# Cross-attention with residual, then a top-two mixture-of-experts layer with token dispatch

A Trainium2 kernel in Tile, and a series of changes to it. Each change is traced through the code, then its result is given.

The input is 64 sequences of 128 tokens with 256 features, and there are eight experts of hidden width 512. Sixteen groups of four sequences go through attention in one software-pipelined loop over `j`, with float32r high and low halves on TensorE, while the generator `dispatch` routes the previous group and scatters each token row, with its gates and token number, into its expert's region of the DRAM tensor `slots`. Blocks of 384 slots are then fetched, sent through one expert's two layers by the generator `experts`, and added into `out` by an accumulating scatter. Plan "A" lists whole blocks known before the last two groups are placed, plan "B" lists the rest, and `prefill` writes empty rows behind each expert's slots so that a partly filled block reads zero gates. Tile orders the accesses to `slots` in the order in which they are traced, except between the DMAs that `declare_no_dep` names.

## The inputs

The reference program's inputs, by name, type and shape:

~~~text
x: float32 [64, 128, 256]
ctx_768: float32 [64, 128, 192]
L0_xattn_w_q: float32 [256, 1024]
L0_xattn_w_k: float32 [192, 1024]
L0_xattn_w_v: float32 [192, 1024]
L0_xattn_w_o: float32 [1024, 256]
L0_xattn_b_o: float32 [256]
L0_ffn_gate: float32 [256, 8]
L0_ffn_W1: float32 [8, 256, 512]
L0_ffn_b1: float32 [8, 512]
L0_ffn_W2: float32 [8, 512, 256]
L0_ffn_b2: float32 [8, 256]
~~~

## The kernel

This version passes the check below.

~~~python
from contextlib import ExitStack
import concourse.bass as bass
import concourse.tile as tile
from concourse import mybir
from concourse.bass import ts
from concourse.masks import make_identity
from concourse._compat import with_exitstack
F32 = mybir.dt.float32
FR = mybir.dt.float32r
BF = mybir.dt.bfloat16
I32 = mybir.dt.int32
AF = mybir.ActivationFunctionType
ALU = mybir.AluOpType
AX = mybir.AxisListType
PSUM = bass.MemoryType.PSUM
TB = 384
class Side:
    PAUSE = "pause"
    def __init__(self, pieces):
        self.pieces, self.stage, self.waits, self.done = pieces, None, False, False
    def step(self):
        got = next(self.pieces, None)
        self.waits = got == self.PAUSE
        if got is None:
            self.done = True
        elif isinstance(got, str) and not self.waits:
            self.stage = got
        return got
    def spare(self):
        if self.done or self.stage is not None or self.waits:
            return 0
        got = self.step()
        return got if isinstance(got, float) else 0
    def finish(self):
        while not self.done and self.stage is None:
            self.step()
    def run(self, stage):
        self.finish()
        assert self.stage == stage, (self.stage, stage)
        self.stage = None
        self.step()
@with_exitstack
def xattn_moe_kernel(
    ctx: ExitStack,
    tc: tile.TileContext,
    x: bass.AP,
    context: bass.AP,
    w_q: bass.AP,
    w_k: bass.AP,
    w_v: bass.AP,
    w_o: bass.AP,
    b_o: bass.AP,
    gate: bass.AP,
    W1: bass.AP,
    b1: bass.AP,
    W2: bass.AP,
    b2: bass.AP,
    out: bass.AP,
):
    nc = tc.nc
    P = 128
    B, S, D = x.shape
    C = context.shape[2]
    INNER = w_q.shape[1]
    DH = 64
    E, _, H = W1.shape
    G = 4
    NG = B // G
    T = G * S
    ND = D // P
    CB = C - P
    NI = INNER // P
    NH = H // P
    SCALE = DH ** -0.5
    EPS = 1e-5
    NTOK = B * S
    AHEAD = T + TB
    REG = NTOK - T + AHEAD
    NB = (2 * NTOK + E * (TB - 1)) // TB
    NBU = 2 * NTOK // TB + E // 2
    NBA = 7
    NT = TB // P
    assert NB % 2 == NBU % 2 and AHEAD % P == 0
    RW = D + E + 1
    TOK = D + E
    keep = ctx.enter_context(tc.tile_pool(name="keep", bufs=1))
    slots = nc.dram_tensor("slots", (E * REG + TB, RW), F32, kind="Internal").ap()
    ident = keep.tile([P, P], F32, name="ident")
    make_identity(nc, ident)
    b1T = keep.tile([P, NH, E], F32, name="b1T")
    free = keep.tile([P, E], F32, name="free")
    for e in range(E):
        nc.gpsimd.memset(free[:, e : e + 1], float(e * REG))
    empty = keep.tile([P, NT, RW], F32, name="empty")
    nc.gpsimd.memset(empty, 0.0)
    def empties():
        emptyi = keep.tile([P, NT], I32, name="emptyi")
        nc.gpsimd.iota(emptyi, pattern=[[P, NT]], base=NTOK, channel_multiplier=1)
        nc.vector.tensor_copy(empty[:, :, TOK], emptyi)
        nc.sync.dma_start(out=slots[E * REG :].rearrange("(i p) d -> p i d", p=P), in_=empty)
        nc.sync.dma_start(out=out[NTOK:].rearrange("(i p) d -> p i d", p=P), in_=empty[:, :, 0:D])
    small = ctx.enter_context(tc.tile_pool(name="small", bufs=2))
    rows = ctx.enter_context(tc.tile_pool(name="rows", bufs=1))
    order = keep.tile([P, G, E], F32, name="order")
    for e in range(E):
        nc.gpsimd.memset(order[:, :, e : e + 1], float(E - e))
    ones = keep.tile([P, P], BF, name="ones")
    nc.vector.memset(ones, 1.0)
    tri = keep.tile([P, P], BF, name="tri")
    nc.gpsimd.affine_select(
        out=tri, in_=ones, pattern=[[1, P]], compare_op=ALU.is_gt, fill=0.0, base=0, channel_multiplier=-1
    )
    toki = rows.tile([P, NG * G], I32, tag="nT", name="toki")
    nc.gpsimd.iota(toki, pattern=[[P, NG * G]], base=0, channel_multiplier=1)
    tok = keep.tile([P, NG * G], F32, name="tok")
    nc.vector.tensor_copy(tok, toki)
    half = keep.tile([P, G], F32, name="half")
    nc.gpsimd.memset(half, -0.5)
    QP = P // 4
    wg = keep.tile([P, ND, QP], F32, name="wg")
    nc.gpsimd.memset(wg, 0.0)
    def layernorm(xs, dst, name):
        mv = small.tile([P, G, 2], F32, tag="mv", name=f"mv_{name}")
        st = small.tile([P, G, 6], F32, tag="st", name=f"st_{name}")
        for t in range(G):
            nc.vector.bn_stats(st[:, t], xs[:, t, :])
            yield 0.35
        for t in range(G):
            nc.vector.bn_aggr(mv[:, t, :], st[:, t])
        yield 0.4
        rs = small.tile([P, G], F32, tag="rs", name=f"rs_{name}")
        nc.vector.tensor_scalar(rs, mv[:, :, 1], EPS, None, ALU.add)
        nc.gpsimd.tensor_tensor(rs, rs, half, ALU.pow)
        yield Side.PAUSE
        for t in range(G):
            nc.vector.tensor_scalar(
                dst[:, t, 0:D], xs[:, t, :], mv[:, t, 0:1], rs[:, t : t + 1], ALU.subtract, ALU.mult
            )
            yield 0.35
    def flat(p):
        return p.rearrange("p t s -> p (t s)")
    scaled = []
    def best(g, n, score, hot):
        m = small.tile([P, G], F32, tag="m", name=f"m{n}_{g}")
        nc.vector.tensor_reduce(m, score, AX.X, ALU.max)
        yield 0.23
        key = small.tile([P, G, E], F32, tag="key", name=f"key{n}_{g}")
        nc.vector.tensor_tensor(key, score, m.unsqueeze(2).to_broadcast([P, G, E]), ALU.is_equal)
        yield 0.23
        nc.vector.tensor_tensor(key, key, order, ALU.mult)
        yield 0.23
        km = small.tile([P, G], F32, tag="km", name=f"km{n}_{g}")
        nc.vector.tensor_reduce(km, key, AX.X, ALU.max)
        yield 0.23
        nc.vector.tensor_tensor(hot, key, km.unsqueeze(2).to_broadcast([P, G, E]), ALU.is_equal)
        yield 0.23
    def dispatch(g, xs):
        yield "out"
        nc.scalar.dma_start(
            out=out[g * T : (g + 1) * T].rearrange("(t p) d -> p t d", p=P), in_=xs
        )
        row = rows.tile([P, G, RW], F32, tag="row", name=f"row_{g}")
        yield from layernorm(xs, row, f"f{g}")
        nc.vector.tensor_copy(row[:, :, TOK], tok[:, ts(g, G)])
        yield "normalised"
        nT = rows.tile([P, ND, T], F32, tag="nT", name=f"nT_{g}")
        for c in range(ND):
            pt = ps_tr.tile([P, G, P], F32, tag="tr", name=f"np_{g}_{c}")
            for t in range(G):
                nc.tensor.transpose(pt[:, t, :], row[:, t, ts(c, P)], ident)
            (nc.scalar.copy if c == 0 else nc.vector.tensor_copy)(nT[:, c], flat(pt))
        yield "logits"
        pl = ps_mm.tile([P, T // 2], F32, tag="mm", name=f"pl_{g}")
        for h in range(2):
            for c in range(ND):
                nc.tensor.matmul(
                    pl[ts(2 * h + c, QP)], wg[:, c], nT[:, c, ts(h, T // 2)], start=True, stop=True
                )
        lg = nT[:, 0, 0 : T // 2]
        nc.scalar.copy(lg, pl)
        yield "turned"
        pg = ps_mm.tile([P, 2, P], F32, tag="mm", name=f"pg_{g}")
        for k in range(2):
            nc.tensor.transpose(pg[:, k], lg[:, ts(k, P)], ident)
        yield Side.PAUSE
        raw = small.tile([P, G, E], F32, tag="praw", name=f"praw_{g}")
        pgv = pg.rearrange("p k (h c e) -> p h k e c", h=2, c=ND)
        for h in range(2):
            nc.vector.tensor_reduce(raw[:, ts(h, 2)], pgv[:, h, :, 0:E], AX.X, ALU.add)
        yield 0.23
        m = small.tile([P, G], F32, tag="gm", name=f"gm_{g}")
        nc.vector.tensor_reduce(m, raw, AX.X, ALU.max)
        yield 0.23
        nc.vector.tensor_tensor(raw, raw, m.unsqueeze(2).to_broadcast([P, G, E]), ALU.subtract)
        yield "exp"
        nc.scalar.activation(raw, raw, AF.Exp)
        yield Side.PAUSE
        s = small.tile([P, G], F32, tag="gs", name=f"gs_{g}")
        nc.vector.tensor_reduce(s, raw, AX.X, ALU.add)
        yield 0.23
        nc.vector.reciprocal(s, s)
        yield 0.23
        nc.vector.tensor_tensor(raw, raw, s.unsqueeze(2).to_broadcast([P, G, E]), ALU.mult)
        yield 0.23
        hot1 = small.tile([P, G, E], F32, tag="hot1", name=f"hot1_{g}")
        yield from best(g, 1, raw, hot1)
        rest = small.tile([P, G, E], F32, tag="rest", name=f"rest_{g}")
        nc.vector.scalar_tensor_tensor(rest, hot1, -2.0, raw, ALU.mult, ALU.add)
        yield 0.23
        hot2 = small.tile([P, G, E], F32, tag="hot2", name=f"hot2_{g}")
        yield from best(g, 2, rest, hot2)
        both = small.tile([P, G + 1, E], BF, tag="both", name=f"both_{g}")
        nc.gpsimd.memset(both[:, G], 0.0)
        nc.vector.tensor_tensor(both[:, 0:G], hot1, hot2, ALU.add)
        yield "places"
        pr = ps_mm.tile([P, G + 1, E], F32, tag="mm", name=f"pr_{g}")
        nc.tensor.matmul(pr, tri, both, start=True, stop=False)
        for t in range(1, G + 1):
            last = t == G
            nc.tensor.matmul(pr[:, t:, :], ones, both[:, : G + 1 - t, :], start=False, stop=last)
        yield Side.PAUSE
        slot = small.tile([P, G, E], F32, tag="slot", name=f"slot_{g}")
        nc.vector.tensor_tensor(
            slot, pr[:, 0:G, :], free.unsqueeze(1).to_broadcast([P, G, E]), ALU.add
        )
        nc.vector.tensor_tensor(free, pr[:, G, :], free, ALU.add)
        yield 0.3
        sel = small.tile([P, 2, G], F32, tag="sel", name=f"sel_{g}")
        nc.vector.tensor_tensor(raw, raw, both[:, 0:G], ALU.mult)
        nc.vector.tensor_tensor(hot1, hot1, slot, ALU.mult)
        yield 0.23
        nc.vector.tensor_reduce(s, raw, AX.X, ALU.add)
        nc.vector.tensor_reduce(sel[:, 0], hot1, AX.X, ALU.add)
        yield 0.23
        nc.vector.tensor_scalar(s, s, 1e-12, None, ALU.max)
        nc.vector.tensor_tensor(hot2, hot2, slot, ALU.mult)
        yield 0.23
        nc.vector.reciprocal(s, s)
        nc.vector.tensor_reduce(sel[:, 1], hot2, AX.X, ALU.add)
        yield 0.23
        nc.vector.tensor_tensor(
            row[:, :, D : D + E], raw, s.unsqueeze(2).to_broadcast([P, G, E]), ALU.mult
        )
        idx = small.tile([P, 2, G], I32, tag="idx", name=f"idx_{g}")
        nc.vector.tensor_copy(idx, sel)
        for k in range(2 * G):
            if k % 3 == 0 or g == NG - 1:
                yield "scatter"
            t, n = divmod(k, 2)
            with tc.issue_after(scaled[-1]):
                d = nc.gpsimd.indirect_dma_start(
                    out=slots,
                    out_offset=bass.IndirectOffsetOnAxis(ap=idx[:, n, t : t + 1], axis=0),
                    in_=row[:, t, :],
                    in_offset=None,
                )
            tc.add_to_no_dep_group("dispatch", d.ins)
            tc.declare_no_dep(d.ins, group="dispatch", reason="each token and choice has its own slot")
            if g >= NG - 2:
                tc.add_to_no_dep_group("last", d.ins)
            if g == NG - 2:
                tc.declare_no_dep(d.ins, group="fill", reason="the empty slots are behind this group's")
    ps_mm = ctx.enter_context(tc.tile_pool(name="ps_mm", bufs=4, space=PSUM))
    ps_tr = ctx.enter_context(tc.tile_pool(name="ps_tr", bufs=2, space=PSUM))
    NK = -(-NTOK // TB)
    def numbered(meta, pattern, base, name):
        i = meta.tile([P] + [n for _, n in pattern], I32, tag="numbers", name=f"{name}i")
        nc.gpsimd.iota(i, pattern=pattern, base=base, channel_multiplier=0)
        f = meta.tile([P] + [n for _, n in pattern], F32, name=name)
        nc.vector.tensor_copy(f, i)
        return f
    def schedule(meta, n, count, begin, name):
        blk = numbered(meta, [[1, n], [0, E + 1]], 0, f"blk{name}")
        cum = meta.tile([P, E + 1], F32, name=f"cum{name}")
        nc.vector.memset(cum[:, 0:1], 0.0)
        nc.vector.tensor_copy(cum[:, 1:], count)
        yield 0.3
        for e in range(1, E):
            nc.vector.tensor_tensor(cum[:, e + 1 : e + 2], cum[:, e + 1 : e + 2], cum[:, e : e + 1], ALU.add)
            yield 0.2
        ge = meta.tile([P, n, E + 1], F32, name=f"ge{name}")
        nc.vector.tensor_tensor(ge, blk, cum.unsqueeze(1).to_broadcast([P, n, E + 1]), ALU.is_ge)
        yield 0.3
        hot = meta.tile([P, n, E], F32, name=f"hot{name}")
        nc.vector.tensor_tensor(hot, ge[:, :, 0:E], ge[:, :, 1:], ALU.subtract)
        shift = meta.tile([P, E], F32, name=f"shift{name}")
        nc.vector.scalar_tensor_tensor(shift, cum[:, 0:E], -float(TB), begin, ALU.mult, ALU.add)
        yield 0.3
        first = meta.tile([P, n, E], F32, name=f"first{name}")
        nc.vector.scalar_tensor_tensor(
            first, blk[:, :, 0:E], float(TB), shift.unsqueeze(1).to_broadcast([P, n, E]), ALU.mult, ALU.add
        )
        yield 0.3
        nc.vector.tensor_tensor(first, first, hot, ALU.mult)
        yield 0.3
        nos = meta.tile([P, 2, n], F32, name=f"nos{name}")
        nc.vector.tensor_reduce(nos[:, 0, :], first, AX.X, ALU.add)
        nc.vector.tensor_reduce(nos[:, 1, :], ge[:, :, 1:E], AX.X, ALU.add)
        yield 0.3
        nc.vector.scalar_tensor_tensor(
            nos[:, 0, :], ge[:, :, E], float(E * REG), nos[:, 0, :], ALU.mult, ALU.add
        )
        nosi = meta.tile([P, 2, n], I32, name=f"nosi{name}")
        nc.vector.tensor_copy(nosi, nos)
        plan[name] = hot, nosi
    def multiples(meta, base, op, name):
        lim = numbered(meta, [[REG, E], [TB, NK]], base, f"lim{name}")
        nc.vector.tensor_tensor(lim, lim, free.unsqueeze(2).to_broadcast([P, E, NK]), op)
        count = meta.tile([P, E], F32, name=f"count{name}")
        nc.vector.tensor_reduce(count, lim, AX.X, ALU.add)
        return count
    def full():
        plan["start"] = numbered(keep, [[REG, E]], 0, "start")
        yield Side.PAUSE
        count = multiples(keep, TB, ALU.is_le, "A")
        yield Side.PAUSE
        yield from schedule(keep, NBA, count, plan["start"], "A")
    plan = {}
    def prefill():
        freei = keep.tile([P, E], I32, name="freei")
        nc.vector.tensor_copy(freei, free)
        for e in range(E):
            r = nc.sync.value_load(freei[0:1, e : e + 1], min_val=e * REG, max_val=e * REG + NTOK - T)
            to = slots[bass.ds(r, AHEAD), :].rearrange("(i p) d -> p i d", p=P)
            for i in range(0, AHEAD // P, NT):
                n = min(NT, AHEAD // P - i)
                d = nc.sync.dma_start(out=to[:, i : i + n], in_=empty[:, 0:n])
                tc.add_to_no_dep_group("fill", d.ins)
                tc.declare_no_dep(d.ins, group="fill", reason="each expert has its own region, and each part its slots")
    def rest(meta):
        done = meta.tile([P, E], F32, name="done")
        nc.vector.tensor_reduce(done, plan["A"][0].rearrange("p n e -> p e n"), AX.X, ALU.add)
        count = multiples(meta, 0, ALU.is_lt, "B")
        total = meta.tile([P, 1], F32, name="total")
        nc.vector.tensor_reduce(total, count, AX.X, ALU.add)
        plan["used"] = meta.tile([P, 1], I32, name="used")
        nc.vector.tensor_copy(plan["used"], total)
        nc.vector.tensor_tensor(count, count, done, ALU.subtract)
        begin = meta.tile([P, E], F32, name="begin")
        nc.vector.scalar_tensor_tensor(begin, done, float(TB), plan["start"], ALU.mult, ALU.add)
        for _ in schedule(meta, NB - NBA, count, begin, "B"):
            pass
    def of(b, what):
        hot, nosi = plan["A" if b < NBA else "B"]
        return (hot if what == "hot" else nosi), (b if b < NBA else b - NBA)
    behind = []
    def numbers(b):
        nosi, k = of(b, "nosi")
        r = nc.sync.value_load(nosi[0:1, 0, k : k + 1], min_val=0, max_val=E * REG)
        e = nc.sync.value_load(nosi[0:1, 1, k : k + 1], min_val=0, max_val=E - 1)
        return r, e
    def fetch(b):
        with tc.issue_after(behind[-1]) if behind else ExitStack():
            r, e = numbers(b)
        w1 = wpool.tile([P, ND, H], F32, tag="w1", name=f"w1_{b}")
        nc.sync.dma_start(
            out=w1,
            in_=W1[bass.ds(e, 1)].rearrange("o (c p) h -> p (o c) h", p=P),
        )
        xb = bpool.tile([P, NT, RW], F32, tag="xb", name=f"xb_{b}")
        d = nc.sync.dma_start(out=xb, in_=slots[bass.ds(r, TB), :].rearrange("(p i) d -> p i d", i=NT))
        if b < NBA:
            tc.declare_no_dep(d.ins, group="last", reason="full blocks end before the last groups' slots")
            tc.declare_no_dep(d.ins, group="fill", reason="full blocks end before the empty slots")
        behind.append(d.ins)
        return xb, w1, e
    def fetch_second(b, e):
        w2 = wpool.tile([P, NH, D], F32, tag="w2", name=f"w2_{b}")
        nc.sync.dma_start(
            out=w2,
            in_=W2[bass.ds(e, 1)].rearrange("o (c p) d -> p (o c) d", p=P),
        )
        bb = wpool.tile([P, D], F32, tag="bb", name=f"bb_{b}", bufs=3)
        nc.sync.dma_start(out=bb, in_=b2[bass.ds(e, 1)].rearrange("o d -> (o d)").partition_broadcast(P))
        return w2, bb
    def split(hi, lo, src):
        nc.scalar.copy(hi, src)
        nc.vector.tensor_tensor(lo, src, hi.bitcast(F32), ALU.subtract)
    def prepare_first(b, xb, w1):
        x_hi = bpool.tile([P, ND, TB], FR, tag="x_hi", name=f"bx_hi_{b}")
        x_lo = bpool.tile([P, ND, TB], FR, tag="x_lo", name=f"bx_lo_{b}")
        w_hi = wpool.tile([P, ND, H], FR, tag="w1_hi", name=f"w1_hi_{b}")
        w_lo = wpool.tile([P, ND, H], FR, tag="w1_lo", name=f"w1_lo_{b}")
        bias = bpool.tile([P, NH], F32, tag="bias", name=f"bias_{b}")
        gt = bpool.tile([P, NT], F32, tag="gt", bufs=4, name=f"gt_{b}")
        tk = bpool.tile([P, NT], I32, tag="tk", bufs=4, name=f"tk_{b}")
        def parts():
            for c in range(ND):
                pt = ps_tr.tile([P, TB], F32, tag="tr", name=f"bxp_{b}_{c}")
                for t in range(NT):
                    nc.tensor.transpose(pt[:, ts(t, P)], xb[:, t, ts(c, P)], ident)
                split(x_hi[:, c], x_lo[:, c], pt)
                split(w_hi[:, c], w_lo[:, c], w1[:, c])
                if c == 0:
                    hot, k = of(b, "hot")
                    bs = bpool.tile([P, NH, E], F32, tag="bs", name=f"bs_{b}")
                    nc.vector.tensor_tensor(
                        bs, b1T, hot[:, k].unsqueeze(1).to_broadcast([P, NH, E]), ALU.mult
                    )
                    nc.vector.tensor_reduce(bias, bs, AX.X, ALU.add)
                if c == 1:
                    hot, k = of(b, "hot")
                    gs = bpool.tile([P, NT, E], F32, tag="gs", name=f"gs_{b}")
                    nc.vector.tensor_tensor(
                        gs, xb[:, :, D : D + E], hot[:, k].unsqueeze(1).to_broadcast([P, NT, E]), ALU.mult
                    )
                    nc.vector.tensor_reduce(gt, gs, AX.X, ALU.add)
                    nc.vector.tensor_copy(tk, xb[:, :, TOK])
                yield
        return (x_hi, x_lo, w_hi, w_lo, bias), (gt, tk), parts()
    def prepare_second(b, w2):
        w_hi = wpool.tile([P, NH, D], FR, tag="w2_hi", name=f"w2_hi_{b}")
        w_lo = wpool.tile([P, NH, D], FR, tag="w2_lo", name=f"w2_lo_{b}")
        def parts():
            for c in range(ND):
                half = ts(c, NH // ND)
                split(w_hi[:, half], w_lo[:, half], w2[:, half])
                yield
        return (w_hi, w_lo), parts()
    def first_layer(b, n, x_hi, x_lo, w_hi, w_lo, bias):
        ph = ps_mm.tile([P, TB], F32, tag="mm", name=f"ph_{b}_{n}")
        for c in range(ND):
            terms = [(w_hi, x_hi), (w_hi, x_lo), (w_lo, x_hi)]
            for k, (w, a) in enumerate(terms):
                nc.tensor.matmul(
                    ph, w[:, c, ts(n, P)], a[:, c], start=(c + k == 0), stop=(c == ND - 1 and k == 2)
                )
        h = hp.tile([P, TB], F32, tag="h", name=f"h_{b}_{n}")
        nc.scalar.activation(h, ph, AF.Relu, bias=bias[:, n : n + 1])
        h_hi = hp.tile([P, TB], FR, tag=f"h_hi{n}", name=f"h_hi_{b}_{n}")
        nc.scalar.activation(h_hi, ph, AF.Relu, bias=bias[:, n : n + 1])
        h_lo = hp.tile([P, TB], FR, tag=f"h_lo{n}", name=f"h_lo_{b}_{n}")
        nc.vector.tensor_tensor(h_lo, h, h_hi.bitcast(F32), ALU.subtract)
        return h_hi, h_lo
    def second_layer(b, t, hs, bb, w_hi, w_lo, gt, tk):
        y = bpool.tile([P, D], F32, tag="y", name=f"y_{b}_{t}", bufs=3)
        pool, tag = (ps_y, "y") if t < 2 else (ps_mm, "mm")
        py = pool.tile([P, D], F32, tag=tag, name=f"py_{b}_{t}")
        for n in range(NH):
            h_hi, h_lo = hs[n]
            terms = [(h_hi, w_hi), (h_hi, w_lo), (h_lo, w_hi)]
            for k, (a, w) in enumerate(terms):
                nc.tensor.matmul(
                    py, a[:, ts(t, P)], w[:, n], start=(n + k == 0), stop=(n == NH - 1 and k == 2)
                )
        nc.vector.tensor_tensor(y, py, bb, ALU.add)
        nc.gpsimd.tensor_tensor(y, y, gt[:, t : t + 1].to_broadcast([P, D]), ALU.mult)
        d = nc.gpsimd.indirect_dma_start(
            out=out,
            out_offset=bass.IndirectOffsetOnAxis(ap=tk[:, t : t + 1], axis=0),
            in_=y,
            in_offset=None,
            compute_op=ALU.add,
        )
        tc.add_to_no_dep_group(f"combine{b}", d.ins)
        tc.declare_no_dep(d.ins, group=f"combine{b}", reason="an expert has a token once")
    def experts(begin, end):
        behind.clear()
        got = {b: fetch(b) for b in range(begin, begin + 2)}
        w2, bb = fetch_second(begin, got[begin][2])
        first, gated, parts = prepare_first(begin, *got[begin][:2])
        yield
        for _ in parts:
            yield
        pend = None
        for b in range(begin, end):
            got.pop(b)
            if b + 2 < end:
                got[b + 2] = fetch(b + 2)
            second, parts2 = prepare_second(b, w2)
            if b + 1 < end:
                following, gated2, parts = prepare_first(b + 1, *got[b + 1][:2])
            hs = []
            for n in range(NH):
                hs.append(first_layer(b, n, *first))
                next(parts if n < ND else parts2, None)
                if pend is not None and n > 0:
                    second_layer(pend[0], n - 1, *pend[1:])
                yield
            pend = (b, hs, bb) + second + gated
            if b + 1 < end:
                w2, bb = fetch_second(b + 1, got[b + 1][2])
            first, gated = following, gated2
        for t in range(NT):
            second_layer(pend[0], t, *pend[1:])
    with ExitStack() as ctx1:
        const = ctx1.enter_context(tc.tile_pool(name="const", bufs=1))
        xpool = ctx1.enter_context(tc.tile_pool(name="xpool", bufs=2))
        one = ctx1.enter_context(tc.tile_pool(name="one", bufs=1))
        two = ctx1.enter_context(tc.tile_pool(name="two", bufs=2))
        early = ctx1.enter_context(ExitStack())
        inputs = early.enter_context(tc.tile_pool(name="inputs", bufs=1, side="right"))
        inputs2 = early.enter_context(tc.tile_pool(name="inputs2", bufs=2, side="right"))
        ps_sc = early.enter_context(tc.tile_pool(name="ps_sc", bufs=1, space=PSUM))
        AB = 2
        def load_x(g):
            xs = xpool.tile([P, G, D], F32, tag="x", name=f"x_{g}")
            nc.sync.dma_start(out=xs, in_=x[g * G : (g + 1) * G].rearrange("b p d -> p b d"))
            return xs
        def load_context(g):
            cs = inputs.tile([P, G, 2 * P], F32, tag="ctx", name=f"ctx_{g}")
            src = context[g * G : (g + 1) * G].rearrange("b p d -> p b d")
            nc.sync.dma_start(out=cs[:, :, 0:C], in_=src)
            nc.sync.dma_start(out=cs[:, :, C : C + CB], in_=src[:, :, P:C])
            return cs
        def halves(dst_hi, dst_lo, src, scale=1.0):
            nc.scalar.mul(dst_hi, src, scale)
            nc.vector.scalar_tensor_tensor(dst_lo, src, scale, dst_hi.bitcast(F32), ALU.mult, ALU.subtract)
        def weights(n, parts, scale=1.0):
            hi = inputs.tile([P, 2, INNER], FR, name=f"w{n}_hi")
            lo = inputs.tile([P, 2, INNER], FR, name=f"w{n}_lo")
            def columns():
                for k in range(2):
                    cols = ts(k, INNER // 2)
                    raw = two.tile([P, 2, INNER // 2], F32, tag="at", bufs=AB, name=f"w{n}_{k}")
                    for r, c, src in parts:
                        nc.sync.dma_start(out=raw[r, c], in_=src[:, cols])
                    yield
                    halves(hi[:, :, cols], lo[:, :, cols], raw, scale)
                    yield
            return (hi, lo), columns()
        def query_weights():
            return weights("q", [(slice(0, P), c, w_q[ts(c, P)]) for c in range(ND)], SCALE)
        def context_weights(n, w):
            lower, upper = slice(0, CB), slice(CB, P)
            return weights(n, [(slice(0, P), 0, w[0:P]), (lower, 1, w[P:C]), (upper, 1, w[P:C])])
        def output_weights():
            hi = const.tile([P, NI, D], FR, name="wo_hi")
            lo = const.tile([P, NI, D], FR, name="wo_lo")
            wov = w_o.rearrange("(c p) n -> p c n", p=P)
            for c in range(2):
                raw = two.tile([P, NI // 2, D], F32, tag="at", bufs=AB, name=f"wo_{c}")
                nc.sync.dma_start(out=raw, in_=wov[:, ts(c, NI // 2)])
                halves(hi[:, ts(c, NI // 2)], lo[:, ts(c, NI // 2)], raw)
            return hi, lo
        def first_bias():
            b1r = const.tile([E * NH, P], F32, name="b1r")
            nc.sync.dma_start(out=b1r, in_=b1.rearrange("e (c p) -> (e c) p", p=P))
            b1p = ps_mm.tile([P, E, NH], F32, tag="mm", name="b1p")
            nc.tensor.transpose(b1p.rearrange("p e n -> p (e n)"), b1r, ident[: E * NH, : E * NH])
            nc.vector.tensor_copy(b1T, b1p.rearrange("p e n -> p n e"))
        turned = []
        def context_side(g):
            cs = cin.pop(g)
            pt = ps_tr.tile([P, G, P], F32, tag="tr", name=f"cap_{g}")
            for t in range(G):
                nc.tensor.transpose(pt[:, t, :], cs[:, t, 0:P], ident)
            a_hi = inputs2.tile([P, T], FR, tag="ca_hi", name=f"ca_hi_{g}")
            nc.scalar.copy(a_hi, flat(pt))
            a_lo = inputs2.tile([P, T], FR, tag="ca_lo", name=f"ca_lo_{g}")
            nc.vector.tensor_tensor(a_lo, flat(pt), a_hi.bitcast(F32), ALU.subtract)
            pt = ps_tr.tile([P, G, P], F32, tag="tr", name=f"cbp_{g}")
            for t in range(G):
                nc.tensor.transpose(pt[:, t, :], cs[:, t, P : 2 * P], ident)
            b = inputs2.tile([P, T], FR, tag="cb", name=f"cb_{g}")
            turned.append(nc.scalar.copy(b, flat(pt)).ins)
            nc.vector.tensor_tensor(b[CB:P], flat(pt)[CB:P], b.bitcast(F32)[CB:P], ALU.subtract)
            return a_hi, a_lo, b
        def normalised(g):
            xn = inputs.tile([P, G, D], F32, tag="xn", name=f"xn_{g}")
            return xn, Side(layernorm(xin[g], xn, f"a{g}"))
        def add_bias(g):
            with tc.issue_after(scaled[-1]):
                nc.gpsimd.tensor_tensor(xin[g], xin[g], bo.unsqueeze(1).to_broadcast([P, G, D]), ALU.add)
        def query_side(g, xn):
            hi = inputs.tile([P, ND, T], FR, tag="x_hi", name=f"x_hi_{g}")
            lo = inputs.tile([P, ND, T], FR, tag="x_lo", name=f"x_lo_{g}")
            def parts():
                for c in range(ND):
                    pt = ps_tr.tile([P, G, P], F32, tag="tr", name=f"xp_{g}_{c}")
                    for t in range(G):
                        nc.tensor.transpose(pt[:, t, :], xn[:, t, ts(c, P)], ident)
                    turned.append(nc.scalar.copy(hi[:, c], flat(pt)).ins)
                    nc.vector.tensor_tensor(lo[:, c], flat(pt), hi[:, c].bitcast(F32), ALU.subtract)
                    yield
            return (hi, lo), parts()
        def context_terms(c, w, cols_c, cols_w):
            a_hi, a_lo, b = c
            hi, lo = w
            return [
                (a_hi[:, cols_c], hi[:, 0, cols_w]),
                (a_lo[:, cols_c], hi[:, 0, cols_w]),
                (a_hi[:, cols_c], lo[:, 0, cols_w]),
                (b[:, cols_c], hi[:, 1, cols_w]),
                (b[0:CB, cols_c], lo[0:CB, 1, cols_w]),
            ]
        def values(g, n, t, c):
            u = n * G + t
            v = one.tile([P, 512], F32, tag=f"v{n}{t}", name=f"v_{g}_{n}_{t}")
            pv = ps_mm.tile([P, 512], F32, tag="mm", name=f"pv_{g}_{u}")
            terms = context_terms(c, wv, ts(t, P), ts(n, 512))
            for k, (a, w) in enumerate(terms):
                nc.tensor.matmul(pv, a, w, start=(k == 0), stop=(k == len(terms) - 1))
            if t%2==1:
                nc.vector.tensor_copy(v, pv)
            else:
                nc.scalar.copy(v, pv)
            vs[n, t] = v
        def project_queries(g, i, xT):
            hi, lo = xT
            pq = ps_mm.tile([P, T], F32, tag="mm", name=f"pq_{g}_{i}")
            terms = []
            for k in range(ND):
                terms += [
                    (wq_hi[:, k, ts(i, P)], hi[:, k]),
                    (wq_hi[:, k, ts(i, P)], lo[:, k]),
                    (wq_lo[:, k, ts(i, P)], hi[:, k]),
                ]
            for k, (w, a) in enumerate(terms):
                nc.tensor.matmul(pq, w, a, start=(k == 0), stop=(k == len(terms) - 1))
            q = inputs2.tile([P, 2, T], FR, tag="q", bufs=QB, name=f"q_{g}_{i}")
            nc.scalar.copy(q[:, 0], pq)
            nc.vector.tensor_tensor(q[:, 1], pq, q.bitcast(F32)[:, 0], ALU.subtract)
            qs = []
            for h in range(2):
                qs.append(inputs2.tile([P, T], FR, tag=f"qs{h}", bufs=SB, name=f"qs_{g}_{i}_{h}"))
                for u in range(2):
                    nc.sync.dma_start(out=qs[h].bitcast(F32)[ts(u, DH)], in_=q.bitcast(F32)[ts(h, DH), u])
            return qs
        def project_keys(g, i, c):
            pk = ps_mm.tile([P, T], F32, tag="mm", name=f"pk_{g}_{i}")
            terms = context_terms(c, wk, slice(0, T), ts(i, P))
            for k, (a, w) in enumerate(terms):
                nc.tensor.matmul(pk, w, a, start=(k == 0), stop=(k == len(terms) - 1))
            pkt = pk.rearrange("p (t k) -> p t k", k=S)
            k = inputs2.tile([P, G, 2, S], FR, tag="k", bufs=QB, name=f"k_{g}_{i}")
            nc.scalar.copy(k[:, :, 0], pkt)
            nc.vector.tensor_tensor(k[:, :, 1], pkt, k.bitcast(F32)[:, :, 0], ALU.subtract)
            ks = []
            for h in range(2):
                ks.append(inputs2.tile([P, G, 2, S], FR, tag=f"ks{h}", bufs=SB + 1, name=f"ks_{g}_{i}_{h}"))
                for u in range(2):
                    nc.sync.dma_start(out=ks[h].bitcast(F32)[ts(u, DH)], in_=k.bitcast(F32)[ts(h, DH)])
            return ks
        def scores(g, i, h, qs, ks):
            if h == 0:
                at[g * NI + i] = two.tile([P, 2, G, S], F32, tag="at", bufs=AB, name=f"at_{g}_{i}")
                sums[g * NI + i] = small.tile([P, 2, G], F32, tag="sm", name=f"sm_{g}_{i}")
            a = at[g * NI + i][:, h]
            sc = ps_sc.tile([P, G, 2, S], F32, tag="sc", name=f"sc_{g}_{i}_{h}")
            for t in range(G):
                nc.tensor.matmul(
                    sc[:, t].rearrange("p u k -> p (u k)"),
                    qs[h][:, ts(t, P)],
                    ks[h][:, t].rearrange("p u k -> p (u k)"),
                    start=True,
                    stop=True,
                )
            nc.scalar.copy(a, sc[:, :, 1])
            mx = small.tile([P, G], F32, tag="mx", name=f"mx_{g}_{i}_{h}")
            nc.vector.tensor_tensor(a, sc[:, :, 0], a, ALU.add)
            nc.vector.tensor_reduce(mx, a, AX.X, ALU.max, negate=True)
            return mx
        def weights_of(g, i, h, mx):
            a, sm = at[g * NI + i], sums[g * NI + i]
            for t in range(G):
                nc.scalar.activation(
                    a[:, h, t], a[:, h, t], AF.Exp, bias=mx[:, t : t + 1], accum_out=sm[:, h, t : t + 1]
                )
        def scale(g, i, h):
            a, sm = at[g * NI + i], sums[g * NI + i]
            rc = small.tile([P, G], F32, tag="rc", name=f"rc_{g}_{i}_{h}")
            nc.vector.reciprocal(rc, sm[:, h])
            d = nc.gpsimd.tensor_tensor(a[:, h], a[:, h], rc.unsqueeze(2).to_broadcast([P, G, S]), ALU.mult)
            scaled.append(d.ins)
        def turn(g, i, at):
            aT = []
            for h in range(2):
                pt = ps_tr.tile([P, G, S], F32, tag="tr", name=f"atp_{g}_{i}_{h}")
                for t in range(G):
                    nc.tensor.transpose(pt[:, t, :], at[:, h, t], ident)
                a = two.tile([P, G, S], F32, tag="aT", name=f"aT_{g}_{i}_{h}")
                turned.append(nc.scalar.copy(a, pt).ins)
                aT.append(a)
            return aT
        def mix(g, i, aT):
            col = i * P % 512
            po = ps_mm.tile([P, T], F32, tag="mm", name=f"av_{g}_{i}")
            for t in range(G):
                for h in range(2):
                    nc.tensor.matmul(
                        po[ts(h, DH), ts(t, P)],
                        vs[i * P // 512, t][:, col + h * DH : col + (h + 1) * DH],
                        aT[h][:, t, :],
                        start=True,
                        stop=True,
                    )
            hi = one.tile([P, T], FR, tag=f"o_hi{i % NO}", name=f"o_hi_{g}_{i}")
            nc.scalar.copy(hi, po)
            lo = one.tile([P, T], FR, tag=f"o_lo{i % NO}", name=f"o_lo_{g}_{i}")
            nc.vector.tensor_tensor(lo, po, hi.bitcast(F32), ALU.subtract)
            return hi, lo
        outputs = {}
        NO = 2
        def project(g, t, oT):
            po, first = outputs.get((g, t), (None, 0))
            for i in range(first, len(oT)):
                if i % NO == 0:
                    po = ps_mm.tile([P, D], F32, tag="mm", name=f"po_{g}_{t}_{i}")
                hi, lo = oT[i]
                terms = [(hi, wo_hi), (hi, wo_lo), (lo, wo_hi)]
                for k, (a, w) in enumerate(terms):
                    nc.tensor.matmul(
                        po, a[:, ts(t, P)], w[:, i], start=(i % NO + k == 0), stop=(i % NO == NO - 1 and k == 2)
                    )
                if i % NO == NO - 1:
                    nc.vector.tensor_tensor(xin[g][:, t, :], po, xin[g][:, t, :], ALU.add)
            outputs[g, t] = po, len(oT)
        NJ = NG * NI
        cT, xT, vs, qk, keys, at, sums = {}, {}, {}, {}, {}, {}, {}
        QB, SB = 2, 2
        wk, wk_parts = context_weights("k", w_k)
        wv, wv_parts = context_weights("v", w_v)
        (wq_hi, wq_lo), wq_parts = query_weights()
        with tc.manual_schedule():
            cin = {0: load_context(0)}
            next(wk_parts)
            next(wv_parts)
            xin = {0: load_x(0)}
            next(wq_parts)
            cT[0] = context_side(0)
            next(wk_parts)
            next(wv_parts)
            xn, norm = normalised(0)
            norm.finish()
            ks = [project_keys(0, i, cT[0]) for i in range(2)]
            next(wq_parts)
            for t in range(G):
                values(0, 0, t, cT[0])
            xT[0], parts = query_side(0, xn)
            for _ in parts:
                pass
            for i in range(2):
                qk[i] = project_queries(0, i, xT[0]), ks[i]
            bo = const.tile([P, D], F32, name="bo")
            nc.sync.dma_start(out=bo, in_=b_o.partition_broadcast(P))
        for parts in (wk_parts, wq_parts, wv_parts):
            for _ in parts:
                pass
        for i in range(2):
            qs, ks = qk.pop(i)
            for h in range(2):
                weights_of(0, i, h, scores(0, i, h, qs, ks))
                if (i, h) != (1, 0):
                    scale(0, i, h)
        add_bias(0)
        qk[2] = project_queries(0, 2, xT[0]), project_keys(0, 2, cT[0])
        keys[3] = project_keys(0, 3, cT[0])
        wo_hi, wo_lo = output_weights()
        first_bias()
        cin[1] = load_context(1)
        nc.sync.dma_start(out=wg[:, :, 0:E], in_=gate.rearrange("(c p) e -> p c e", p=P))
        empties()
        oT = []
        routing = norm = Side(iter(()))
        def spare(time):
            while time > 0:
                left = time
                for side in (routing, norm):
                    time -= side.spare()
                if time == left:
                    break
            for side in (routing, norm):
                side.waits = False
        ctx2 = ExitStack()
        ctx2.enter_context(tc.manual_schedule(engines={mybir.EngineType.PE, mybir.EngineType.Activation, mybir.EngineType.DVE}))
        for j in range(NJ):
            if j == NJ:
                ctx2.close()
            g, i = divmod(j, NI)
            g2 = (j - 1) // NI
            more = g + 1 < NG
            route = routing.run if j >= NI else lambda stage: None
            spare([1.5,1.5][i % 2])
            if j + 1 < NJ:
                scale(*divmod(j + 1, NI), 0)
            if j + 3 < NJ:
                g3, i3 = divmod(j + 3, NI)
                qk[j + 3] = project_queries(g3, i3, xT[g3]), keys.pop(j + 3)
            if j + 4 < NJ:
                g3, i3 = divmod(j + 4, NI)
                keys[j + 4] = project_keys(g3, i3, cT[g3])
            if i == 4:
                route("exp")
            if i == 7:
                route("scatter")
            if i % NO == 0 and j > 0:
                for t in range(2):
                    project(g2, t, oT)
            spare([0.4,0][i % 2])
            aT = turn(g, i, at.pop(j))
            if j + 2 < NJ:
                qs, ks = qk.pop(j + 2)
                mx = scores(*divmod(j + 2, NI), 0, qs, ks)
            if i == 4 and more:
                norm.finish()
                xT[g + 1], parts = query_side(g + 1, xn)
                for _ in parts:
                    pass
            if 0 < j < NJ - 1:
                weights_of(*divmod(j + 1, NI), 1, mxb)
            if i % NO == 0 and j > 0:
                for t in range(2, G):
                    project(g2, t, oT)
                if i == 0:
                    routing = Side(dispatch(g2, xin.pop(g2)))
                    routing.finish()
                    oT = []
            if i == 2:
                route("normalised")
            spare([1.0,1.0][i % 2])
            if 0 < j < NJ - 1:
                scale(*divmod(j + 1, NI), 1)
            if i < G:
                values(g, 1, i, cT[g])
            elif more:
                values(g + 1, 0, i - G, cT[g + 1])
            if g == 0 and i == 2:
                cT[1] = context_side(1)
            if i == 6 and g + 2 < NG:
                cT[g + 2] = context_side(g + 2)
            oT.append(mix(g, i, aT))
            if i == 2:
                route("logits")
            if i == 3:
                route("turned")
            if i == 5:
                route("places")
            spare([0.6, 0.6][i % 2])
            if j + 2 < NJ:
                mxb = scores(*divmod(j + 2, NI), 1, qs, ks)
                weights_of(*divmod(j + 2, NI), 0, mx)
            if i == 0 and j > 0:
                routing.run("out")
            if i > 5:
                route("scatter")
            if more:
                if i == 1:
                    xin[g + 1] = load_x(g + 1)
                elif i == 2:
                    xn, norm = normalised(g + 1)
                elif i == 4:
                    add_bias(g + 1)
                    if g + 2 < NG:
                        cin[g + 2] = load_context(g + 2)
            if not more and i == 1:
                norm = Side(full())
            if not more and i == 6:
                routing.finish()
                prefill()
            if not more and i == 5:
                norm.finish()
                early.close()
                wpool = ctx.enter_context(tc.tile_pool(name="wpool", bufs=2, side="right"))
                bpool = ctx.enter_context(tc.tile_pool(name="bpool", bufs=2, side="right"))
                hp = ctx.enter_context(tc.tile_pool(name="hp", bufs=2, side="right"))
                ps_y = ctx.enter_context(tc.tile_pool(name="ps_y", bufs=2, space=PSUM))
                work = experts(0, NBU)
                next(work)
            if not more and i > 5:
                next(work)
                next(work)
        if NJ >= NJ:
            ctx2.close()
        for t in range(G):
            project(NG - 1, t, oT)
        routing = Side(dispatch(NG - 1, xin.pop(NG - 1)))
        routing.run("out")
        routing.finish()
    meta = ctx.enter_context(tc.tile_pool(name="meta", bufs=1))
    for n, _ in enumerate(work):
        if routing.stage and n not in (4,):
            routing.run(routing.stage)
            routing.finish()
        if n == 8:
            rest(meta)
    used = nc.values_load(plan["used"][0:1, 0:1], min_val=0, max_val=NB)
    for b in range(NBU, NB, 2):
        with tc.If(used > b):
            for _ in experts(b, min(b + 2, NB)):
                pass
_INS = [
    "x", "ctx_768", "L0_xattn_w_q", "L0_xattn_w_k", "L0_xattn_w_v", "L0_xattn_w_o", "L0_xattn_b_o",
    "L0_ffn_gate", "L0_ffn_W1", "L0_ffn_b1", "L0_ffn_W2", "L0_ffn_b2",
]
def kernel(**inputs):
    import numpy as _np
    import concourse.bacc as _bacc
    import concourse.tile as _tile
    from concourse import mybir as _mybir
    from concourse.bass_utils import run_bass_kernel_spmd as _run
    nc = _bacc.Bacc("TRN2", target_bir_lowering=False, num_devices=1)
    arrays, args = {}, []
    for name in _INS:
        a = _np.ascontiguousarray(inputs[name])
        arrays[f"in_{name}_dram"] = a
        args.append(nc.dram_tensor(f"in_{name}_dram", a.shape, _mybir.dt.from_np(a.dtype), kind="ExternalInput").ap())
    b, s, d = inputs["x"].shape
    args.append(nc.dram_tensor("out_dram", (b * s + TB, d), _mybir.dt.float32, kind="ExternalOutput").ap())
    with _tile.TileContext(nc) as tc:
        xattn_moe_kernel(tc, *args)
    r = _run(nc, [arrays], core_ids=[0])
    return r.results[0]["out_dram"][: b * s].reshape(b, s, d)
~~~

## The check

Each version is built for the chip and then run in the instruction-level simulator with its race detector on. The run must end, and the outputs must be finite and agree with the reference within bounds. A version can fail by a data race (a PSUM bank conflict among them), a semaphore race, a deadlock, NaN or inf, wrong values, a read of memory that it has not written, or a refusal by the build. The simulator fills memory that was never written with NaN and refuses most reads of bytes that still belong to an earlier tile. Tile gives a tile its slot at its first write; tiles of one tag take their slots in the order in which the code first writes them, while other ready work may be reordered; a deadlock over slots is found when the kernel is built.

## Change 1, to the kernel above

~~~diff
--- before.py
+++ after.py
@@ -78,7 +78,7 @@
     REG = NTOK - T + AHEAD
     NB = (2 * NTOK + E * (TB - 1)) // TB
     NBU = 2 * NTOK // TB + E // 2
-    NBA = 7
+    NBA = 10
     NT = TB // P
     assert NB % 2 == NBU % 2 and AHEAD % P == 0
     RW = D + E + 1
@@ -264,13 +264,13 @@
     ps_tr = ctx.enter_context(tc.tile_pool(name="ps_tr", bufs=2, space=PSUM))
     NK = -(-NTOK // TB)
     def numbered(meta, pattern, base, name):
-        i = meta.tile([P] + [n for _, n in pattern], I32, tag="numbers", name=f"{name}i")
+        i = meta.tile([P] + [n for _, n in pattern], I32, tag=f"numbers{name[-1]}", name=f"{name}i")
         nc.gpsimd.iota(i, pattern=pattern, base=base, channel_multiplier=0)
         f = meta.tile([P] + [n for _, n in pattern], F32, name=name)
         nc.vector.tensor_copy(f, i)
         return f
     def schedule(meta, n, count, begin, name):
-        blk = numbered(meta, [[1, n], [0, E + 1]], 0, f"blk{name}")
+        blk = series["blk" + name]
         cum = meta.tile([P, E + 1], F32, name=f"cum{name}")
         nc.vector.memset(cum[:, 0:1], 0.0)
         nc.vector.tensor_copy(cum[:, 1:], count)
@@ -303,19 +303,23 @@
         nosi = meta.tile([P, 2, n], I32, name=f"nosi{name}")
         nc.vector.tensor_copy(nosi, nos)
         plan[name] = hot, nosi
-    def multiples(meta, base, op, name):
-        lim = numbered(meta, [[REG, E], [TB, NK]], base, f"lim{name}")
+    def prepare(meta, n, base, name):
+        series["lim" + name] = numbered(meta, [[REG, E], [TB, NK]], base, f"lim{name}")
+        series["blk" + name] = numbered(meta, [[1, n], [0, E + 1]], 0, f"blk{name}")
+    def multiples(meta, op, name):
+        lim = series["lim" + name]
         nc.vector.tensor_tensor(lim, lim, free.unsqueeze(2).to_broadcast([P, E, NK]), op)
         count = meta.tile([P, E], F32, name=f"count{name}")
         nc.vector.tensor_reduce(count, lim, AX.X, ALU.add)
         return count
     def full():
-        plan["start"] = numbered(keep, [[REG, E]], 0, "start")
+        plan["start"] = numbered(keep, [[REG, E]], 0, "startA")
+        prepare(keep, NBA, TB, "A")
         yield Side.PAUSE
-        count = multiples(keep, TB, ALU.is_le, "A")
+        count = multiples(keep, ALU.is_le, "A")
         yield Side.PAUSE
         yield from schedule(keep, NBA, count, plan["start"], "A")
-    plan = {}
+    plan, series = {}, {}
     def prefill():
         freei = keep.tile([P, E], I32, name="freei")
         nc.vector.tensor_copy(freei, free)
@@ -327,10 +331,11 @@
                 d = nc.sync.dma_start(out=to[:, i : i + n], in_=empty[:, 0:n])
                 tc.add_to_no_dep_group("fill", d.ins)
                 tc.declare_no_dep(d.ins, group="fill", reason="each expert has its own region, and each part its slots")
+            yield
     def rest(meta):
         done = meta.tile([P, E], F32, name="done")
         nc.vector.tensor_reduce(done, plan["A"][0].rearrange("p n e -> p e n"), AX.X, ALU.add)
-        count = multiples(meta, 0, ALU.is_lt, "B")
+        count = multiples(meta, ALU.is_lt, "B")
         total = meta.tile([P, 1], F32, name="total")
         nc.vector.tensor_reduce(total, count, AX.X, ALU.add)
         plan["used"] = meta.tile([P, 1], I32, name="used")
@@ -847,7 +852,8 @@
                 norm = Side(full())
             if not more and i == 6:
                 routing.finish()
-                prefill()
+                fills = prefill()
+                next(fills)
             if not more and i == 5:
                 norm.finish()
                 early.close()
@@ -855,6 +861,8 @@
                 bpool = ctx.enter_context(tc.tile_pool(name="bpool", bufs=2, side="right"))
                 hp = ctx.enter_context(tc.tile_pool(name="hp", bufs=2, side="right"))
                 ps_y = ctx.enter_context(tc.tile_pool(name="ps_y", bufs=2, space=PSUM))
+                meta = ctx.enter_context(tc.tile_pool(name="meta", bufs=1, side="right"))
+                prepare(meta, NB - NBA, 0, "B")
                 work = experts(0, NBU)
                 next(work)
             if not more and i > 5:
@@ -867,12 +875,12 @@
         routing = Side(dispatch(NG - 1, xin.pop(NG - 1)))
         routing.run("out")
         routing.finish()
-    meta = ctx.enter_context(tc.tile_pool(name="meta", bufs=1))
     for n, _ in enumerate(work):
-        if routing.stage and n not in (4,):
+        next(fills, None)
+        if routing.stage and n % 2 == 0:
             routing.run(routing.stage)
             routing.finish()
-        if n == 8:
+        if n == 14:
             rest(meta)
     used = nc.values_load(plan["used"][0:1, 0:1], min_val=0, max_val=NB)
     for b in range(NBU, NB, 2):
~~~

The change raises `NBA` to 10, prepares the number series early, yields between `prefill`'s experts, and respaces the last group's routing and `rest`. Two things are to be checked: whether each expert's fill is traced before the last group's scatters into the same slots, and whether the ten "A" blocks and the "B" blocks run under `used` cover every occupied slot.

`next(fills)` at `i == 6` copies `free` into `freei` and traces expert 0's fill; `next(fills, None)` traces experts 1 to 7 at `n` 0 to 6. Routing moves at even `n`: "normalised" at 0, then "logits", "turned", "exp", "places" at 8, and eight scatters at 10 to 24. Of the scatters, only group 14's waive "fill", so the last group's wait for every fill. `freei` was taken before "places" moves `free`, so each fill starts behind group 14.

When plan "A" is counted at `i == 2`, `free` holds groups 0 to 13, 14336 rows. 14336 − 8 × 383 exceeds 29 × 384, so at least 30 whole blocks exist and all ten A blocks are whole. After five earlier `next(work)` calls, block `b` is fetched at `n = 4b - 10`: block 10 at 30, behind `rest(meta)` at 14 and the last scatter at 24. `rest` counts begun blocks, at most 50, and subtracts `done`, so 40 "B" blocks suffice. Blocks up to 45 always run, and the pairs at 46 and 48 run when `used > b`.

Verdict: it passes the check.

Result: the version passed the check.

## Change 2, to the kernel above

~~~diff
--- before.py
+++ after.py
@@ -78,7 +78,7 @@
     REG = NTOK - T + AHEAD
     NB = (2 * NTOK + E * (TB - 1)) // TB
     NBU = 2 * NTOK // TB + E // 2
-    NBA = 7
+    NBA = 10
     NT = TB // P
     assert NB % 2 == NBU % 2 and AHEAD % P == 0
     RW = D + E + 1
@@ -110,7 +110,7 @@
     nc.gpsimd.affine_select(
         out=tri, in_=ones, pattern=[[1, P]], compare_op=ALU.is_gt, fill=0.0, base=0, channel_multiplier=-1
     )
-    toki = rows.tile([P, NG * G], I32, tag="nT", name="toki")
+    toki = keep.tile([P, NG * G], I32, name="toki")
     nc.gpsimd.iota(toki, pattern=[[P, NG * G]], base=0, channel_multiplier=1)
     tok = keep.tile([P, NG * G], F32, name="tok")
     nc.vector.tensor_copy(tok, toki)
@@ -133,7 +133,7 @@
         nc.gpsimd.tensor_tensor(rs, rs, half, ALU.pow)
         yield Side.PAUSE
         for t in range(G):
-            nc.vector.tensor_scalar(
+            last = nc.vector.tensor_scalar(
                 dst[:, t, 0:D], xs[:, t, :], mv[:, t, 0:1], rs[:, t : t + 1], ALU.subtract, ALU.mult
             )
             yield 0.35
~~~

The change raises `NBA` to 10, gives `toki` its own tile in `keep`, and binds a result in `layernorm` to `last`. Two things are to be checked: whether the "A" blocks read no slot written by the DMAs whose dependencies `fetch` waives, and whether the "A" blocks and the "B" blocks run under `used` cover every occupied slot.

`norm = Side(full())` is set at the end of `i == 1` of the last group, and the second `spare` call at `i == 2` traces `multiples(keep, TB, ALU.is_le, "A")`. Group 14's "places" runs only at `i == 5`, so `free` then covers groups 0 to 13, which is 14 × 1024 = 14336 rows. Eight remainders are at most 8 × 383 rows, so at least 30 whole blocks exist, and all ten A blocks end at or below `free`. The group "last" holds scatters of groups 14 and 15, whose slots begin at `free`, and "fill" starts behind group 14.

`rest(meta)` at `n == 8` follows "places" at 5, so `free` is final. Begun blocks number at most (16384 + 3064) // 384 = 50; without the ten in `done`, 40 remain, which is `NB - NBA`. Block 10 is fetched at `n` 30, after the last scatter at 13. Blocks up to 45 always run, and later pairs run when `used > b`.

`toki` still feeds the copy into `tok`, and `last` only names a result.

Verdict: it passes the check.

Result: the version passed the check.

## Change 3, to the kernel above

This one passes the check and is taken as given; a later change starts from it.

~~~diff
--- before.py
+++ after.py
@@ -264,7 +264,7 @@
     ps_tr = ctx.enter_context(tc.tile_pool(name="ps_tr", bufs=2, space=PSUM))
     NK = -(-NTOK // TB)
     def numbered(meta, pattern, base, name):
-        i = meta.tile([P] + [n for _, n in pattern], I32, tag="numbers", name=f"{name}i")
+        i = meta.tile([P] + [n for _, n in pattern], I32, tag=f"numbers{name[-1]}", name=f"{name}i")
         nc.gpsimd.iota(i, pattern=pattern, base=base, channel_multiplier=0)
         f = meta.tile([P] + [n for _, n in pattern], F32, name=name)
         nc.vector.tensor_copy(f, i)
~~~

## Change 4, on top of change 3

~~~diff
--- before.py
+++ after.py
@@ -327,6 +327,7 @@
                 d = nc.sync.dma_start(out=to[:, i : i + n], in_=empty[:, 0:n])
                 tc.add_to_no_dep_group("fill", d.ins)
                 tc.declare_no_dep(d.ins, group="fill", reason="each expert has its own region, and each part its slots")
+            yield
     def rest(meta):
         done = meta.tile([P, E], F32, name="done")
         nc.vector.tensor_reduce(done, plan["A"][0].rearrange("p n e -> p e n"), AX.X, ALU.add)
@@ -847,7 +848,8 @@
                 norm = Side(full())
             if not more and i == 6:
                 routing.finish()
-                prefill()
+                fills = prefill()
+                next(fills)
             if not more and i == 5:
                 norm.finish()
                 early.close()
~~~

The change makes `prefill` a generator that yields after each expert, and calls `next(fills)` once where `prefill()` was called. Two things are to be checked: whether the fill DMAs of all `E` experts are issued, and whether every row of `slots` read by the blocks from `NBA` on has been written before its `fetch`.

`fills = prefill()` runs nothing of the body, and `next(fills)` runs it to the first `yield`. That covers the copy into `freei` and expert 0's pass: 896 rows are seven parts of 128, written by three DMAs. The generator then rests at expert 0's `yield`, and the `work` loop advances only `work`, `routing` and `rest(meta)`. The passes for experts 1 to 7, 21 DMAs, are never traced.

Blocks 0 to 6 come from plan "A" and are whole. From block 7 on, plan "B" counts with `ALU.is_lt` every block an expert has begun, and `fetch` reads 384 rows through `slots[bass.ds(r, TB), :]`. Behind expert 0's `free` those rows hold `empty`. In the regions of experts 1 to 7 the scatters are the only writers and stop at `free`, so an expert whose count is no multiple of 384 leaves the rest of its last block unwritten.

Only seven counts that were all multiples of 384 would avoid this. The fetch of such a last block reads rows that still hold NaN; on a chip they would be stale gates and token numbers.

Verdict: it produces NaN or inf.

Result: the version produced NaN or inf.

~~~text
NonfiniteError: slots has 99375 nan elements, 97.65625%
~~~

## Change 5, to the kernel above

~~~diff
--- before.py
+++ after.py
@@ -327,6 +327,7 @@
                 d = nc.sync.dma_start(out=to[:, i : i + n], in_=empty[:, 0:n])
                 tc.add_to_no_dep_group("fill", d.ins)
                 tc.declare_no_dep(d.ins, group="fill", reason="each expert has its own region, and each part its slots")
+            yield
     def rest(meta):
         done = meta.tile([P, E], F32, name="done")
         nc.vector.tensor_reduce(done, plan["A"][0].rearrange("p n e -> p e n"), AX.X, ALU.add)
@@ -847,7 +848,8 @@
                 norm = Side(full())
             if not more and i == 6:
                 routing.finish()
-                prefill()
+                fills = prefill()
+                next(fills)
             if not more and i == 5:
                 norm.finish()
                 early.close()
@@ -869,6 +871,8 @@
         routing.finish()
     meta = ctx.enter_context(tc.tile_pool(name="meta", bufs=1))
     for n, _ in enumerate(work):
+        if n % 2 == 0:
+            next(fills, None)
         if routing.stage and n not in (4,):
             routing.run(routing.stage)
             routing.finish()
~~~

The change makes `prefill` a generator that yields after each expert, advanced once at its old place and then at every even `n` of the `work` loop. Two things are to be checked: whether every expert's fill is traced before the last group's scatters into the same slots, and whether all fills are traced before the first `fetch` of a block from plan "B".

`next(fills)` at `i == 6` takes `freei` from `free` as group 14 left it and traces expert 0's fill. In the loop the fills advance at even `n`: experts 1 to 4 at 0, 2, 4 and 6, expert 5 at 8, expert 6 at 10, expert 7 at 12. Routing runs at every `n` but 4, so "places" comes at 5 and scatter `k` at `n = 6 + k`, after that pass's fill. Expert 5's fill is therefore traced after scatters 0 and 1, expert 6's after 0 to 3, and expert 7's after 0 to 5.

A fill covers 896 rows from `freei`, which include every row that group 15 takes in that region. The fills waive dependencies only against "fill", and of the scatters only group 14's waive that group, so Tile makes these late fills wait for the earlier scatters and then overwrite them. Token rows become `empty` rows with zero gates, and sequences of the last group lose what experts 5, 6 and 7 owe them.

The second place holds: the last fill is traced at 12, and block 7, the first of plan "B", is fetched at 18. The later blocks of experts 5, 6 and 7 in that plan read the overwritten rows, so `out` is wrong.

Verdict: it gives wrong values.

Result: the version gave wrong values.

~~~text
output 0 (64, 128, 256): relative error 4.944e-02 (under 2e-2 is asked for); farthest at (60, 53, 205): -1.460307240486145 for -4.5127787590026855
~~~
